# A change to a kernel

A Trainium2 kernel in raw Bass. Each change is traced through the code before it is run; then its result is given, and at the end why.

## The inputs

The reference program's inputs, by name, type and shape:

~~~text
x: float32 [3125, 256]
src: int32 [50000]
dst: int32 [50000]
edge_attr_16: float32 [50000, 16]
L0_gnn_mW1: float32 [528, 512]
L0_gnn_mb1: float32 [512]
L0_gnn_mW2: float32 [512, 256]
L0_gnn_mb2: float32 [256]
L0_gnn_uW1: float32 [512, 512]
L0_gnn_ub1: float32 [512]
L0_gnn_uW2: float32 [512, 256]
L0_gnn_ub2: float32 [256]
L1_gnn_W1: float32 [256, 256]
L1_gnn_b1: float32 [256]
L1_gnn_W2: float32 [256, 256]
L1_gnn_b2: float32 [256]
L1_gnn_W3: float32 [256, 256]
L1_gnn_b3: float32 [256]
~~~

## The kernel

This version passes the check below. Parts that the changes do not touch are left out, as marked.

~~~python
from contextlib import ExitStack
import concourse.bass as bass
from concourse import mybir
P = 128
ALU = mybir.AluOpType
ACT = mybir.ActivationFunctionType
AX = mybir.AxisListType
F32 = mybir.dt.float32
BF16 = mybir.dt.bfloat16
F16 = mybir.dt.float16
U16 = mybir.dt.uint16
F32R = mybir.dt.float32r
I32 = mybir.dt.int32
N = 3125
E = 50000
D = 256
HID = 512
EF = 16
# ... lines 19 to 27 left out
LASTC = E - FULLP * COLS
PADKEY = NW * P
WINS = NW + 1
CHK = 7
CW = 458
# ... lines 33 to 36 left out
PAIRS = E // (2 * P) + NW
NT = 2 * PAIRS
FREE = 2 * -(-E // (2 * P))
NS = -(-(-(-E // P) + NW * CHK) // 8) * 8
LT = NT + 2
BANKS = 4
HG = 5
KT = -(-NT // P)
# ... lines 45 to 50 stand in the diff
ROW = 2 + SPLITS * EF // 2
EW = SPLITS * EF
LC = 4
assert NT % LC == 0
CHUNK = 512
CHUNKS = N // CHUNK
PER = CHUNK // P
HEAVY = 4096
assert CHUNKS * CHUNK == (NW - 1) * P and E // HEAVY < P // 2 and TAIL <= P // 2
assert COLS * P >= E and COLS * P - E <= 2 * P and BLOCKS * CH == COLS and (NT - FREE) % 2 == 0 and CHK * CW >= NW * P
assert LEAD + 2 * NW + 1 < BLOCKS and BINS <= 256
def inside(t, n):
    return 0 <= t < n
def blocks_of(nc, eng, table, first, n):
    _, got = nc.values_load_multi_w_load_instructions(
        table[0:1, first:first + n], engines=[eng.engine], min_val=0, max_val=(NW - 1) * 2 * HID,
        skip_runtime_bounds_check_because="the map counts at most NW - 1 source blocks before a pair of tiles")
    return {first + k: w for k, w in enumerate(got)}
class Names:
# ... lines 70 to 73 left out
    def ps(self, name, shape, dt=F32):
        return self.stack.enter_context(self.nc.psum_tensor(name, shape, dt))
    def sem(self, name):
        return self.stack.enter_context(self.nc.semaphore(name))
class Chain:
    def __init__(self, eng, sem):
        self.eng, self.sem, self.n = eng, sem, 0
# ... lines 81 to 84 left out
def sort_and_embed(nc, io, dr, keep):
    TLAG = 3
    with ExitStack() as stack:
# ... lines 88 to 146 left out
        spread = late32[:, 2 * NS:2 * NS + 4 * P].rearrange("p (n q k) -> p n q k", n=2, q=2)
# ... lines 148 to 189 left out
        pT = g.ps("pT", [P, HID])
# ... lines 191 to 202 left out
        consts = g.sem("consts")
# ... lines 204 to 249 left out
        def _(sp):
# ... lines 251 to 259 left out
            def load_feat(m):
                if m >= 2:
                    sp.wait_ge(rest_ready, 2 * (m - 1))
                at = m * 2 * CH * EF
                sp.dma_start(feat[0:EVENP, m % 2, :, :].rearrange("p t f -> p (t f)"),
                             feat_rows[0:EVENP, at:at + 2 * CH * EF]).then_inc(feat_in[m % 2], 16)
                sp.dma_start(feat[EVENP:FULLP, m % 2, :, :].rearrange("p t f -> p (t f)"),
                             feat_rows[EVENP:FULLP, at:at + 2 * CH * EF]).then_inc(feat_in[m % 2], 16)
                size = 2 * CH * EF if m < LASTC // (2 * CH) else LASTC * EF - at
                if size > 0:
                    sp.dma_start(feat[FULLP:FULLP + 1, m % 2, :, :].rearrange("p t f -> p (t f)")[:, 0:size],
                                 feat_last[:, at:at + size]).then_inc(feat_in[m % 2], 16)
# ... lines 272 to 316 left out
        def _(pool):
# ... lines 318 to 325 left out
            nc.gpsimd.iota(step_i[:, :], [[1, NS]], base=0, channel_multiplier=0).then_inc(set_up, 1)
# ... lines 327 to 340 left out
        def _(act):
# ... lines 342 to 352 left out
            act.dma_start(we[:, :], io["L0_gnn_mW1"][2 * D:2 * D + EF, :]).then_inc(w_in, 16)
            act.dma_start(b1[:, :], io["L0_gnn_mb1"].rearrange("(p n) -> p n", p=1)).then_inc(w_in, 16)
            act.dma_start(uw1_h[:, :, :], io["L0_gnn_uW1"][0:D, :].rearrange("(k p) n -> p k n", p=P)).then_inc(u_in, 16)
# ... lines 356 to 359 left out
            def upper_parts(k):
# ... lines 361 to 365 left out
                nc.scalar.copy(hi3, e.unsqueeze(2).to_broadcast([P, CH, 3, EF])).then_inc(hi3_ready, 1)
# ... lines 367 to 389 left out
            for k in range(BLOCKS):
# ... lines 391 to 395 left out
                if odd == 1 and 0 <= s < NW:
# ... lines 397 to 400 left out
                    nc.scalar.copy(hT[:, s % 2, :], pT[:, 0:D]).then_inc(ht_ready, 1)
# ... lines 402 to 406 left out
                if odd == 0 and 0 <= s - 1 < NW:
                    w = s - 1
                    act.wait_ge(a_done, w + 1)
                    nc.scalar.copy(a_part(w, 0), pA[:, :]).then_inc(a_hi, 1)
                if odd == 1 and 0 <= s - 1 < NW:
# ... lines 412 to 417 left out
                    nc.scalar.copy(bst[:, w % 2, :], pB[:, :]).then_inc(b_ready, 1)
# ... lines 419 to 430 left out
        def _(dve):
# ... lines 432 to 447 left out
            for b in range(WINS):
                v.tensor_scalar(onehot_src[:, b, :], hi16[0][:, :], float(b), None, ALU.is_equal).then_inc(hist_ready, 1)
# ... lines 450 to 453 left out
            for c in range(CHK):
                v.tensor_scalar(onehot_ck[:, :, c, :], ck[:, :].rearrange("p (n j) -> p n j", j=2 * CH), float(c), None,
                                ALU.is_equal).then_inc(hist_ready, 1)
# ... lines 457 to 461 left out
            v.memset(ones[:, :], 1.0).then_inc(consts, 1)
            v.memset(X[:, CH, :, :], 0.0).then_inc(consts, 1)
# ... lines 464 to 478 left out
            for s in range(CH):
                v.scalar_tensor_tensor(out=share[:, s, :], in0=same_ck[:, :], scalar=earlier[:, s:s + 1],
                                       in1=before_ck[:, :], op0=ALU.mult, op1=ALU.add).then_inc(consts, 1)
            dve.wait_ge(consts, 2 + CH)
            def bins_of(k):
                if k >= 2:
                    dve.wait_ge(moved_on, k - 1)
                for j in range(CH):
                    v.tensor_scalar(U[:, k % 2, j, :], bin_iota[:, :], bin_f[:, k * CH + j:k * CH + j + 1], None,
                                    ALU.is_equal).then_inc(u_ready, 1)
# ... lines 489 to 509 left out
            v.tensor_copy(bin_iota[:, :], bins_i[:, :]).then_inc(consts, 1)
            v.tensor_scalar(before16[:, :], keep.iota[:, :], part[:, 0:1], None, ALU.is_gt).then_inc(consts, 1)
            dve.wait_ge(consts, 4 + CH)
            bins_of(0)
            v.tensor_scalar(upto16[:, :], keep.iota[:, :], part[:, 0:1], None, ALU.is_le).then_inc(consts, 1)
            v.tensor_copy(keep.iota16[:, :], keep.iota[:, :]).then_inc(consts, 1)
            v.tensor_scalar(keep.ident[:, :], keep.iota[:, :], part[:, 0:1], None, ALU.is_equal).then_inc(consts, 1)
            v.tensor_scalar(keep.ident16[:, :], keep.iota[:, :], part[:, 0:1], None, ALU.is_equal).then_inc(consts, 1)
            v.tensor_scalar(before_m[:, :], keep.iota[:, :], part[:, 0:1], None, ALU.is_gt).then_inc(consts, 1)
            v.tensor_copy(ck_row[:, :], ck_i[:, :, :].rearrange("p w c -> p (w c)")).then_inc(consts, 1)
            v.tensor_copy(step_f[:, :], step_i[:, :]).then_inc(consts, 1)
            dve.wait_ge(consts, 11 + CH)
# ... lines 522 to 545 left out
            def lower_parts(k):
                dve.wait_ge(mid2_ready, k + 1)
                f16 = ring16[:, k % RING, :, :]
                v.tensor_tensor(f16[:, :, 4 + 5 * EF:4 + 6 * EF], rest[:, k % 2, :, :],
                                f16[:, :, 4 + 3 * EF:4 + 4 * EF], ALU.subtract).then_inc(payload, 1)
            def targets_of(k):
# ... lines 552 to 557 left out
                for t in range(CH):
                    at = k * CH + t
# ... lines 560 to 565 left out
            def layer_norm():
# ... lines 567 to 573 left out
                v.tensor_tensor(we_part[2][:, :], we_r[:, :], we_part[1][:, :], ALU.subtract).then_inc(we_parts, 1)
# ... lines 575 to 579 left out
            LASTB = BUCKETS - 1
            HS = NS // 2
            def column(row, n, q):
                size = min(P, LASTB - n * P)
# ... lines 584 to 586 left out
            def ended_of(n):
                size = min(P, LASTB - n * P)
                link(v.tensor_scalar(ended[0:size, n, :], step_f[0:size, :], col[0:size, n, 0:1], None, ALU.is_ge))
            def spread_of(n, q):
                size = min(P, LASTB - n * P)
                link(v.tensor_scalar(spread[0:size, n, q, :], ones[0:size, :], col[0:size, n, q + 1:q + 2], None,
                                     ALU.mult))
            def tables(k):
# ... lines 595 to 645 left out
                if k == 20:
                    dve.sem_inc(tables_ready, 1)
                if k == 22:
                    dve.wait_ge(tables_done, 3)
                    link(v.tensor_scalar(keep.step_bucket[:, 0:HS], pH[0:1, 0:HS], 1.0, None, ALU.add))
                    v.tensor_copy(bucket_i[:, 0:HS], pH[0:1, 0:HS]).then_inc(tables_ready, 1)
                if k == 23:
                    dve.wait_ge(tables_done, 4)
                    link(v.tensor_scalar(keep.step_bucket[:, HS:NS], pH[0:1, 0:HS], 1.0, None, ALU.add))
                    v.tensor_copy(bucket_i[:, HS:NS], pH[0:1, 0:HS]).then_inc(tables_ready, 1)
                if 24 <= k < 26:
                    n = k - 24
                    dve.wait_ge(tables_done, 5 + n)
                    v.tensor_tensor(keep.step_tile[:, n * HS:(n + 1) * HS], pH[:, 0:HS],
                                    step_f[:, n * HS:(n + 1) * HS], ALU.add).then_inc(tables_ready, 1)
# ... lines 661 to 672 left out
            for k in range(BLOCKS):
# ... lines 674 to 689 left out
                if odd == 0 and 0 <= s - 1 < NW:
                    w = s - 1
                    dve.wait_ge(a_hi, w + 1)
                    v.tensor_tensor(a_part(w, 1), pA[:, :], a_part(w, 0).bitcast(F32), ALU.subtract).then_inc(a_lo, 1)
# ... lines 694 to 704 left out
        def _(pe):
            mm = nc.tensor.matmul
# ... lines 707 to 714 left out
            mm(sum_all, ones[0:HP, :], G[0:HP, :], start=True, stop=True).then_inc(sums_done, 1)
# ... lines 716 to 739 left out
            LASTB = BUCKETS - 1
            HS = NS // 2
            def step_row(n, q):
                for m in range(2):
                    size = min(P, LASTB - m * P)
# ... lines 745 to 747 left out
            def tables(k):
                if k == 6:
                    pe.wait_ge(tables_ready, 1)
                    mm(pH[:, 0:PAIRS], ones[0:NW - 1, :], ended_w, start=True, stop=True).then_inc(tables_done, 1)
# ... lines 752 to 774 left out
            for k in range(BLOCKS):
                if k == 0:
                    pe.wait_ge(base_copied, 1)
                    pe.wait_ge(consts, 4 + CH)
                    before(0)
                    pe.wait_ge(consts, 5 + CH)
                if k == 2:
                    pe.wait_ge(consts, 11 + CH)
# ... lines 783 to 821 left out
def edge_mlp(nc, io, dr, keep):
    with ExitStack() as stack:
# ... lines 824 to 826 left out
        GRP = 4
# ... lines 828 to 839 left out
        turned = g.sb("turned", [P, 2, 2 * P], F32R)
# ... lines 841 to 845 left out
        ub2 = g.sb("ub2", [P, D])
        iota_i = g.sb("iota_cw_i", [P, CW], I32)
        ends_after = g.sb("ends_after", [P, NW])
        pair_m = g.sb("pair_m", [P, KP])
        col_f = brow[:, 0:2, :].rearrange("p s n -> p (s n)")[:, 0:2 * NT].rearrange("p (q t) -> p q t", q=2)
        cols_i = keep.cols[:, :, :].rearrange("p t w -> p (t w)").bitcast(I32).rearrange("p (t w) -> p t w", w=2)
        pT32 = [g.ps(f"pTurn{n}", [P, HID]) for n in range(2)]
        pT = [t[:, :].bitcast(BF16) for t in pT32]
        pE = [g.ps(f"pEdge{n}", [P, 2 * HID]) for n in range(2)]
        pN = [g.ps(f"pNode{n}", [P, HID]) for n in range(2)]
        cols_copied = g.sem("cols_copied")
        rows_in = [g.sem(f"rows_in{n}") for n in range(LCS)]
        b_in = [g.sem(f"b_in{n}") for n in range(BR)]
        oh_ready = g.sem("oh_ready2")
        turn_done = g.sem("turn_done")
        turn_copied = g.sem("turn_copied")
        edge_done = g.sem("edge_done")
        pre_ready = g.sem("pre_ready")
# ... lines 864 to 868 left out
        ub_in = g.sem("ub_in")
        ub_added = g.sem("ub_added")
        ids_ready = g.sem("ids_ready")
# ... lines 872 to 877 stand in the diff
        @block.sync
        def _(sp):
            for m in range(QUADS):
                if m >= LCS:
                    sp.wait_ge(pre_ready, 2 * (m - LCS + 1))
# ... lines 883 to 887 left out
            sp.wait_ge(edge_done, PAIRS)
            sp.dma_start(keep.mw2, io["L0_gnn_mW2"].rearrange("(k p) n -> p k n", p=P)).then_inc(keep.w_in, 16)
            for half in range(2):
                sp.dma_start(keep.uw1[:, 2 * half:2 * half + 2, :],
                             io["L0_gnn_uW1"][D:2 * D, half * D:(half + 1) * D].rearrange("(k p) n -> p k n", p=P)
# ... lines 893 to 898 left out
        def _(pool):
            nc.gpsimd.iota(iota_i[:, :], [[1, CW]], base=0, channel_multiplier=0).then_inc(ids_ready, 1)
            for t in range(NT):
# ... lines 902 to 905 left out
                if t >= BR:
                    pool.wait_ge(pre_ready, (t - BR) // 2 + 1)
# ... lines 908 to 918 left out
            pool.wait_ge(pre_ready, (NT - BR) // 2 + 1)
            nc.gpsimd.tensor_copy(col_f[:, 0, :], keep.cols[:, :, 0]).then_inc(col_ready, 1)
            nc.gpsimd.tensor_copy(col_f[:, 1, :], cols_i[:, :, 1]).then_inc(col_ready, 1)
        @block.tensor
        def _(pe):
            mm = nc.tensor.matmul
            at = blocks_of(nc, pe, keep.pair_at, 0, GRP)
# ... lines 926 to 937 left out
            def edge(p):
                pe.wait_ge(turn_copied, p + 1)
                if p >= 2:
                    pe.wait_ge(pre_ready, p - 1)
                for n in range(2):
                    to = pE[p % 2][:, n * HID:(n + 1) * HID]
                    mm(to, turned_e[:, p % 2, n * P:(n + 1) * P], keep.we[:, :], start=True, stop=False)
                    for k in range(2):
                        last = mm(to, turned[:, p % 2, n * P:(n + 1) * P],
                                  keep.A[:, 2 * HID + k * HID:][:, bass.ds(at[p], HID)], start=False, stop=(k == 1))
                last.then_inc(edge_done, 1)
            def node(p):
# ... lines 950 to 953 left out
                mm(pN[p % 2][:, :], oh[:, q % OHQ, j, :].bitcast(F32), whole[:, p % WHOLE, :], start=True, stop=False)
                pe.wait_ge(upper_ready, p + 1)
                mm(pN[p % 2][:, :], oh[:, q % OHQ, j + 1, :], upper[:, p % SPLIT, :], start=False, stop=False)
# ... lines 957 to 976 stand in the diff
                    turn(i)
                if 0 <= i - 1 < PAIRS:
                    edge(i - 1)
# ... lines 980 to 986 stand in the diff
        def _(act):
            for i in range(PAIRS + 2):
                if i < PAIRS:
# ... lines 990 to 992 left out
                    nc.scalar.activation(turned[:, i % 2, :], pT[i % 2][:, 0:2 * P], ACT.Copy,
                                         accum_out=keep.pair_deg[:, i:i + 1])
                    nc.scalar.copy(turned_e[:, i % 2, :], pT[i % 2][0:EW, 2 * P:4 * P]).then_inc(turn_copied, 1)
                p = i - 2
                if p >= 0:
                    act.wait_ge(pre_ready, p + 1)
# ... lines 999 to 1002 left out
                    if p >= SPLIT:
                        act.wait_ge(node_done, p - SPLIT + 1)
# ... lines 1005 to 1021 stand in the diff
            v.memset(keep.sums[:, 0:HID], 0.0).then_inc(sums_ready, 1)
            at = {}
            def one_hots(q):
# ... lines 1025 to 1027 left out
                v.tensor_tensor(oh[:, q % OHQ, :, :], keep.iota[:, :].unsqueeze(1).to_broadcast([P, LC, P]),
                                rows[:, q % LCS, :, 0].unsqueeze(2).to_broadcast([P, LC, P]), ALU.is_equal
                                ).then_inc(oh_ready, 1)
            def add_target(p):
# ... lines 1032 to 1039 left out
                v.tensor_tensor(pre[:, p % 2, :], pE[p % 2][:, :],
                                brow[:, at_row:at_row + 2, :].rearrange("p t n -> p (t n)"), ALU.add
                                ).then_inc(pre_ready, 1)
# ... lines 1043 to 1049 left out
            def add_pair(p):
# ... lines 1051 to 1055 left out
                v.scalar_tensor_tensor(out=keep.sums[:, bass.ds(at[p], HID)],
                                       in0=keep.sums[:, bass.ds(at[max(p - 1, 0)], HID)],
                                       scalar=keep.going_on[:, p:p + 1], in1=pN[p % 2][:, :],
                                       op0=ALU.mult, op1=ALU.add).then_inc(sums_ready, 1)
            def constants():
                link = keep.link
                for m in range(KT):
                    v.tensor_scalar(keep.part_m[:, m:m + 1], keep.part[:, :], float(m * P), None, ALU.add
                                    ).then_inc(consts, 1)
                link(v.memset(keep.fresh[:, :], 0.0))
                v.tensor_copy(keep.fresh[:, CW:CW + P], keep.ident16[:, :]).then_inc(consts, 1)
                for m in range(KP):
# ... lines 1068 to 1070 left out
                    link(v.tensor_copy(keep.pair_w[:, m, 0:1], ends_after[:, 0:1]))
                    link(v.tensor_tensor(keep.pair_w[:, m, 1:NW], ends_after[:, 1:NW], ends_after[:, 0:NW - 1],
                                         ALU.subtract))
# ... lines 1074 to 1082 stand in the diff
                    one_hots(i // 2 + 1)
                if 0 <= i - 1 < PAIRS:
                    add_target(i - 1)
                if 0 <= i - 2 < PAIRS:
                    lower_part(i - 2)
                if 0 <= i - 4 < PAIRS:
                    add_pair(i - 4)
                if i == 0:
# ... lines 1091 to 1102 stand in the diff
        g = Names(nc, stack)
        SLOTS, OUTS = 8, 4
        GRP = 4
# ... lines 1106 to 1109 left out
        turned, fresh, iota_cw, pair_w, degT = keep.turned, keep.fresh, keep.iota_cw, keep.pair_w, keep.degT
        src_s = g.sb("src_s", [P, NS])
        dst_s = g.sb("dst_s", [P, NS])
        src_oh = g.sb("src_oh", [P, SLOTS, P], BF16)
        dst_oh = g.sb("dst_oh", [P, SLOTS, CW], BF16)
        rows = g.sb("c_rows", [P, OUTS, CW], U16)
        mb2 = g.sb("mb2", [P, D])
        late_u = g.sb("late_u", [P, 8, 2, D])
        low, mw2, uw1, uw2 = keep.low, keep.mw2, keep.uw1, keep.uw2
        agg, aggT = low[:, 16, D:2 * D], low[:, 17, D:2 * D]
        sT, uT = keep.spans[:, 0:HID], keep.spans[:, HID:2 * HID]
        stats = g.sb("stats3", [P, NW, 6])
        mv = g.sb("mv3", [P, NW, 2])
        std = g.sb("std3", [P, NW])
        pC = g.ps("pC", [P, BANKS * HID])
        bank = [pC[:, n * HID:(n + 1) * HID] for n in range(BANKS)]
        pS = g.ps("pS3", [P, HID])
# ... lines 1127 to 1134 stand in the diff
        dst_ready = g.sem("dst_ready")
        allowed = g.sem("allowed")
        step_done = g.sem("step_done")
# ... lines 1138 to 1140 left out
        deg_read = g.sem("deg_read")
# ... lines 1142 to 1155 left out
        def first_step(i, u):
            return min(NS, (i * UNITS + u) * NS // (TURNS * UNITS))
        def known_u(w):
            if w < 12:
                return low[:, 2 * w:2 * w + 2, 0:D]
            if w < 14:
                return low[:, 2 * w - 12:2 * w - 10, D:2 * D]
            if w < 17:
                return low[:, 2 * w - 10:2 * w - 8, D:2 * D]
            return late_u[:, w - 17, :, :]
        def with_loops(b):
            at = min(max(CW + (b % CHK) * CW - (b // CHK) * P, 0), CW + P)
            return fresh[:, at:at + CW]
# ... lines 1169 to 1176 stand in the diff
                    pool.wait_ge(step_done, s - SLOTS + 2)
                nc.gpsimd.tensor_scalar(src_oh[:, s % SLOTS, :], keep.iota16[:, :], src_s[:, s:s + 1], None,
                                        ALU.is_equal).then_inc(src_ready, 1)
        @block.vector
# ... lines 1181 to 1192 stand in the diff
                if s % SHARE == 0:
                    v.tensor_scalar(src_oh[:, s % SLOTS, :], keep.iota16[:, :], src_s[:, s:s + 1], None,
                                    ALU.is_equal).then_inc(src_own, 1)
                v.tensor_scalar(dst_oh[:, s % SLOTS, :], iota_cw[:, :], dst_s[:, s:s + 1], None, ALU.is_equal
                                ).then_inc(dst_ready, 1)
            made = 0
            for i in range(TURNS):
                for u in range(UNITS):
                    upto = min(NS, first_step(i, u) + AHEAD)
# ... lines 1202 to 1204 left out
                    if u == 0 and i < NW:
                        dve.wait_ge(st_done, i + 1)
                        if i >= 1:
# ... lines 1208 to 1215 stand in the diff
                        r = keep.resid[:, w, :]
                        v.tensor_tensor(r, r, pX[:, 0:D], ALU.add).then_inc(x_ready, 1)
                        dve.wait_ge(x_ready, w + 1)
                        v.bn_stats(stats[:, w, :], r).then_inc(stat_ready, 1)
                    if u == 4 and i < NW:
# ... lines 1221 to 1223 left out
                        else:
                            dve.wait_ge(deg_read, 1)
                            dve.wait_ge(w_in, 16 * 5)
                        v.scalar_tensor_tensor(out=agg[:, :], in0=mb2[:, :], scalar=keep.deg_src[:, i:i + 1],
                                               in1=pG[:, 0:D], op0=ALU.mult, op1=ALU.add).then_inc(agg_ready, 1)
                    if u == 7 and i < NW:
# ... lines 1230 to 1232 left out
                        v.tensor_copy(aggT[:, :], pG[:, D:2 * D]).then_inc(at_ready, 1)
# ... lines 1234 to 1254 left out
        def _(sp):
            sp.dma_start(mb2[:, :], io["L0_gnn_mb2"].partition_broadcast(P)).then_inc(w_in, 16)
            later = EARLY_U
            for s0 in range(0, NS, GRP):
                _, bucket = nc.values_load_multi_w_load_instructions(
                    keep.step_bucket[0:1, s0:s0 + GRP], engines=[sp.engine], min_val=1, max_val=BUCKETS)
                for j in range(GRP):
                    sp.wait_ge(zeroed, bucket[j])
# ... lines 1263 to 1290 stand in the diff
                    _, got = nc.values_load_multi_w_load_instructions(
                        keep.step_bank[0:1, s:s + GRP], engines=[pe.engine], min_val=0, max_val=(BANKS - 1) * HID,
                        skip_runtime_bounds_check_because="the low bits of a bucket's number, times a bank's size")
                    at.update(enumerate(got))
# ... lines 1295 to 1300 left out
                mm(pC[:, bass.ds(at[s % GRP], CW)], src_oh[:, s % SLOTS, :], dst_oh[:, s % SLOTS, :], start=False,
                   stop=False, skip_group_check=True).then_inc(step_done, 1)
            def message(i, half):
# ... lines 1304 to 1310 left out
                for k in range(2 * half, 2 * half + 2):
                    last = mm(pG[:, 0:D], sT[:, k * P:(k + 1) * P], mw2[:, k, :], start=(k == 0), stop=(k == 3))
                if half == 1:
                    last.then_inc(agg_done, 1)
            def hidden(w, m):
                if m == 0:
# ... lines 1317 to 1322 stand in the diff
                if m == 3:
                    last.then_inc(u_done, 1)
            def update(w, half):
                if half == 0:
                    pe.wait_ge(u_ready, w + 1)
# ... lines 1328 to 1334 stand in the diff
                    last.then_inc(x_done, 1)
            for i in range(TURNS):
                for u in range(UNITS):
                    if u == 0 and i < NW:
                        if i >= 1:
                            pe.wait_ge(st_ready, i)
                        for k in range(4):
# ... lines 1342 to 1347 stand in the diff
                        message(i, u - 3)
                    if u == 7 and i < NW:
                        pe.wait_ge(agg_ready, i + 1)
                        for k in range(2):
                            last = nc.tensor.transpose(pG[:, D + k * P:D + (k + 1) * P], agg[:, k * P:(k + 1) * P],
                                                       keep.ident[:, :])
                        last.then_inc(at_done, 1)
                    if 5 <= u <= 8 and 0 <= i - 1 < NW:
                        hidden(i - 1, u - 5)
                    for s in range(first_step(i, u), first_step(i, u + 1)):
# ... lines 1358 to 1370 stand in the diff
                end = act.value_load(keep.ends[0:1, b:b + 1], min_val=0, max_val=NS)
                act.wait_ge(step_done, end + 1)
                act.wait_ge(zeroed, b + 1)
                if b >= OUTS:
                    act.wait_ge(c_out[b % OUTS], 16 * (b // OUTS))
                nc.scalar.copy(rows[:, b % OUTS, :], bank[b % BANKS][:, 0:CW]).then_inc(copied, 1)
                act.wait_ge(copied, b + 1)
                if b + BANKS < BUCKETS:
                    nc.scalar.copy(bank[b % BANKS][:, 0:CW], with_loops(b + BANKS)).then_inc(zeroed, 1)
                act.dma_start(out[:, w, c * CW:(c + 1) * CW], rows[:, b % OUTS, :]).then_inc(c_out[b % OUTS], 16)
# ... lines 1381 to 1384 left out
def graph_layers(nc, io, dr, keep, out):
    with ExitStack() as stack:
# ... lines 1387 to 1391 left out
        PART = N // PARTS
# ... lines 1393 to 1398 left out
        rounded = g.sb("rounded", [P, PART], F32R)
# ... lines 1400 to 1494 left out
        def _(pool):
            pool.wait_ge(rank_used, 1)
            for win in range(NW):
                nc.gpsimd.tensor_scalar(pick[:, win, :], keep.iota[:, :], slot[:, win:win + 1], heavy[:, win:win + 1],
                                        ALU.is_equal, ALU.mult).then_inc(pick_ready, 1)
# ... lines 1500 to 1508 left out
        def _(dve):
# ... lines 1510 to 1534 left out
            def last_part(q):
                at = slice(q * PART, (q + 1) * PART)
# ... lines 1537 to 1541 left out
                v.scalar_tensor_tensor(out=F_last[:, at], in0=rounded[:, :].bitcast(F32), scalar=upper_half[:, 0:1],
                                       in1=last_rows[:, at], op0=ALU.mult, op1=ALU.add).then_inc(last_ready, 1)
# ... lines 1544 to 1559 left out
            def sum_tail(k):
# ... lines 1561 to 1564 left out
                v.tensor_tensor(z_tail[:, :], from_[0:TAIL, 0:D], z_low[:, :], ALU.add).then_inc(sum_ready, 1)
            def with_bias(k, win):
# ... lines 1567 to 1570 left out
                if k < L - 1:
                    if i >= 2:
                        dve.wait_ge(h_ready, NW + i - 1)
                    to, add = tmp[0:n, i % 2, :], bias[0:n, k, :]
                else:
                    dve.wait_ge(b3_added, win + 1)
                    to = add = keep.resid[0:n, win, :]
# ... lines 1578 to 1606 left out
        def _(act):
# ... lines 1608 to 1628 left out
            def read_chunk(k, c):
# ... lines 1630 to 1634 left out
                for half in range(2):
                    nc.scalar.copy(zT[:, m % 2, half, :], pO[m % 2][half][:, :]).then_inc(z_ready, 1)
            def read_tail(k):
# ... lines 1638 to 1641 left out
                nc.scalar.copy(z_low[:, :], from_[0:TAIL, D:2 * D]).then_inc(low_ready, 1)
# ... lines 1643 to 1685 left out
        def _(pe):
            mm = nc.tensor.matmul
            def heavy_ranks():
                pe.wait_ge(heavy_ready, 1)
                mm(pO[1][0][:, 0:NW], keep.before_m[:, :], heavy[:, :], start=True, stop=True)
                mm(pO[1][0][:, 32:32 + NW], keep.ones[:, :], heavy[:, :], start=True, stop=True).then_inc(picks_done, 1)
# ... lines 1692 to 1732 left out
            def tail(k):
# ... lines 1734 to 1739 left out
                to = pL if k == 0 else pP
# ... lines 1741 to 1750 left out
            def project(k, win):
# ... lines 1752 to 1760 left out
                for half in range(2):
                    if win == LASTW:
                        left = zT_tail[:, half, :]
                    else:
                        at = (win % PER) * P
# ... lines 1766 to 1791 left out
def build(nc, io, out):
    dr, keep = Store(), Store()
    with ExitStack() as stack:
        g = Names(nc, stack)
        keep.own = g.sem("dve_own")
# ... lines 1797 to 1800 left out
        keep.resid = g.sb("resid", [P, NW, D])
        keep.iota = g.sb("iota", [P, P])
        keep.iota16 = g.sb("iota16", [P, P], BF16)
        keep.ident = g.sb("ident", [P, P])
        keep.ident16 = g.sb("ident16", [P, P], BF16)
        keep.part = g.sb("part", [P, 1])
        keep.before_m = g.sb("before_m", [P, P])
        keep.ones = g.sb("ones", [P, P])
        keep.dis = g.sb("dis", [P, NW])
        keep.deg_src = g.sb("deg_src", [P, NW])
        keep.rstd = g.sb("rstd_k", [P, NW])
        keep.nmr = g.sb("nmr_k", [P, NW])
        keep.ends = g.sb("ends", [1, BUCKETS], I32)
        with ExitStack() as inner:
# ... lines 1815 to 1817 left out
            keep.step_tile = keep.steps[:, 2 * NS:3 * NS].bitcast(F32)
            keep.step_at = keep.steps[:, 3 * NS:4 * NS].bitcast(F32)
            keep.pair_at = k.sb("pair_at", [1, PAIRS], I32)
            keep.going_on = k.sb("going_on", [P, PAIRS])
# ... lines 1822 to 1827 left out
            with ExitStack() as parts:
                below = Names(nc, parts)
                below.sb("below", [P, 33 * HID])
                keep.rounded = below.sb("rounded_lists", [P, (2 * WINS - 33) * HID], F32R)
            with ExitStack() as high:
                more = Names(nc, high)
                keep.sums = more.sb("sums", [P, WINS * 2 * HID])
                keep.cols = more.sb("cols", [P, NT, 2])
                keep.pair_deg = more.sb("pair_deg", [P, PAIRS])
                keep.fresh = more.sb("fresh", [P, 2 * CW + P], BF16)
                keep.iota_cw = more.sb("iota_cw", [P, CW], F16)
                keep.pair_w = more.sb("pair_w", [P, KP, NW])
                keep.part_m = more.sb("part_m", [P, KT])
                keep.w_in = more.sem("w_in3")
                keep.h_in = [more.sem(f"h_in3_{n}") for n in range(2)]
                keep.low = keep.sums[:, 0:NW * 2 * HID].rearrange("p (w n) -> p w n", w=NW)[:, :, HID:2 * HID]
                keep.mw2, keep.uw2 = keep.low[:, 0:4, D:2 * D], keep.low[:, 4:8, D:2 * D]
                keep.uw1 = keep.low[:, 8:12, D:2 * D]
                keep.spans = keep.sums[:, NW * 2 * HID:WINS * 2 * HID]
                keep.turned = keep.rounded[:, 17 * HID:19 * HID].rearrange("p (q m k) -> p q m k", q=2, m=KT)
                keep.degT = keep.low[:, NW - 1, 0:KP * P].rearrange("p (m k) -> p m k", m=KP)
                keep.chosen = lambda m, n: keep.rounded[:, (4 * m + 2 * n) * HID:][:, 0:HS]
                edge_mlp(nc, io, dr, keep)
                build_and_update(nc, io, dr, keep)
        graph_layers(nc, io, dr, keep, out)
_INS = ["x", "src", "dst", "edge_attr_16", "L0_gnn_mW1", "L0_gnn_mb1", "L0_gnn_mW2", "L0_gnn_mb2", "L0_gnn_uW1",
# ... lines 1854 to 1870 left out
~~~

## The check

Each version is built for the chip and then run in the instruction-level simulator with its race detector on. The run must end, and the outputs must be finite and agree with the reference within bounds. A version can fail by a data race, a semaphore race, a deadlock, NaN or inf, wrong values, a read of memory that it has not written, or a refusal by the build. The simulator fills memory that was never written with NaN and refuses most reads of bytes that still belong to an earlier tile. The race detector takes semaphore waits and drains, with what follows from them, as order. Queue order serves between TensorE's matmuls and transposes, except in the row-tile case below; on another engine it does not order a compute instruction's write after an earlier compute instruction's read, whatever the distance. It also counts as data races, when nothing orders them, two engines on one PSUM bank and 32-partition quadrant, reads included; two matmuls from different row tiles of one tiling mode into one bank and quadrant; and two Pool instructions in which different Q7 cores both read or both write the same 16 partitions, the cores being counted from each operand's start partition. A wait on an engine's compute instruction covers its earlier compute instructions. Most reads of SBUF or PSUM bytes last written under another tensor's name are refused, padding included.

## Change 1, to the kernel above

~~~diff
--- before.py
+++ after.py
@@ -45,6 +45,8 @@
 KP = -(-PAIRS // P)
 HS = NS // 2
 EARLY_U = 4
+FIRST_KT = -(-HS // P)
+assert FIRST_KT <= KT
 RING = 4
 LEAD = 4
 SPLITS = 6
@@ -872,6 +874,9 @@
         col_ready = g.sem("col_ready")
         lists_done = g.sem("lists_done")
         lists_copied = g.sem("lists_copied")
+        degrees_done = g.sem("degrees_done")
+        degrees_copied = g.sem("degrees_copied")
+        first_gathered = g.sem("first_gathered")
         consts = g.sem("consts_e")
         chosen_ready = g.sem("chosen_ready")
         block = stack.enter_context(nc.Block(no_gpsimd_drain=True))
@@ -957,20 +962,36 @@
                 pe.wait_ge(lower_ready, p + 1)
                 mm(pN[p % 2][:, :], oh[:, q % OHQ, j + 1, :], lower[:, p % SPLIT, :], start=False, stop=True
                    ).then_inc(node_done, 1)
-            def turn_lists():
+            def turn_degrees():
                 pe.wait_ge(turn_copied, PAIRS)
-                pe.wait_ge(col_ready, 2)
-                for q in range(2):
-                    for m in range(KT):
-                        size = min(P, NT - m * P)
-                        nc.tensor.transpose(pT32[q][0:size, m * P:(m + 1) * P], col_f[:, q, m * P:m * P + size],
-                                            keep.ident[:, :])
-                pe.wait_ge(pre_ready, PAIRS - 1)
                 for m in range(KP):
                     size = min(P, PAIRS - m * P)
-                    last = nc.tensor.transpose(pE[0][0:size, m * P:(m + 1) * P], keep.pair_deg[:, m * P:m * P + size],
+                    last = nc.tensor.transpose(pT32[0][0:size, m * P:(m + 1) * P], keep.pair_deg[:, m * P:m * P + size],
                                                keep.ident[:, :])
+                last.then_inc(degrees_done, 1)
+            def turn_lists():
+                pe.wait_ge(col_ready, 2)
+                pe.wait_ge(pre_ready, PAIRS)
+                for m in range(KT):
+                    for q in range(2):
+                        size = min(P, NT - m * P)
+                        at = q * HID + m * P
+                        last = nc.tensor.transpose(pE[1][0:size, at:at + P], col_f[:, q, m * P:m * P + size],
+                                                   keep.ident[:, :])
                 last.then_inc(lists_done, 1)
+            def open_banks():
+                pe.wait_ge(degrees_copied, KP)
+                pe.wait_ge(consts, KT + 2)
+                for to in (pT32[0][:, 0:CW], pT32[1][:, 0:CW], pE[0][:, 0:CW], pE[0][:, HID:HID + CW]):
+                    mm(to, keep.fresh[:, 0:P], keep.fresh[:, 0:CW], start=True, stop=True)
+            def gather_first():
+                pe.wait_ge(lists_copied, 4)
+                pe.wait_ge(chosen_ready, FIRST_KT)
+                for q in range(2):
+                    for m in range(FIRST_KT):
+                        last = mm(pE[1][:, q * HID:q * HID + HS], keep.turned[:, q, m, :], keep.chosen(m, 0),
+                                  start=(m == 0), stop=(m == FIRST_KT - 1))
+                last.then_inc(first_gathered, 1)
             pe.wait_ge(sums_ready, 1)
             for i in range(PAIRS + 3):
                 if i < PAIRS:
@@ -980,7 +1001,12 @@
                 if 0 <= i - 3 < PAIRS:
                     node(i - 3)
                 if i == PAIRS:
+                    turn_degrees()
+                if i == PAIRS + 1:
                     turn_lists()
+                if i == PAIRS + 2:
+                    open_banks()
+                    gather_first()
                 if i % GRP == 0 and 0 < i < PAIRS:
                     at.update(blocks_of(nc, pe, keep.pair_at, i, min(GRP, PAIRS - i)))
         @block.scalar
@@ -1005,17 +1031,19 @@
                     nc.scalar.activation(upper[:, p % SPLIT, :], pre[:, p % 2, HID:2 * HID], ACT.Relu
                                          ).then_inc(upper_ready, 1)
             act.wait_ge(edge_done, PAIRS)
-            act.wait_ge(lists_done, 1)
-            for q in range(2):
-                full, size = KT - 1, NT - (KT - 1) * P
-                nc.scalar.copy(keep.turned[:, q, 0:full, :], pT32[q][:, 0:full * P].rearrange("p (m k) -> p m k", m=full)
-                               ).then_inc(lists_copied, 1)
-                nc.scalar.copy(keep.turned[0:size, q, full, :], pT32[q][0:size, full * P:KT * P]
-                               ).then_inc(lists_copied, 1)
+            act.wait_ge(degrees_done, 1)
             for m in range(KP):
                 size = min(P, PAIRS - m * P)
-                nc.scalar.copy(keep.degT[0:size, m, :], pE[0][0:size, m * P:(m + 1) * P]).then_inc(lists_copied, 1)
-            act.wait_ge(lists_copied, 4 + KP)
+                nc.scalar.copy(keep.degT[0:size, m, :], pT32[0][0:size, m * P:(m + 1) * P]).then_inc(degrees_copied, 1)
+            act.wait_ge(lists_done, 1)
+            full, size = KT - 1, NT - (KT - 1) * P
+            for q in range(2):
+                nc.scalar.copy(keep.turned[:, q, 0:full, :],
+                               pE[1][:, q * HID:q * HID + full * P].rearrange("p (m k) -> p m k", m=full)
+                               ).then_inc(lists_copied, 1)
+                nc.scalar.copy(keep.turned[0:size, q, full, :], pE[1][0:size, q * HID + full * P:q * HID + KT * P]
+                               ).then_inc(lists_copied, 1)
+            act.wait_ge(lists_copied, 4)
         @block.vector
         def _(dve):
             v = nc.vector
@@ -1074,9 +1102,8 @@
                 dve.wait_ge(ids_ready, 1)
                 v.tensor_copy(keep.iota_cw[:, :], iota_i[:, :]).then_inc(consts, 1)
             def choose(m):
-                for n in range(2):
-                    v.tensor_scalar(keep.chosen(m, n), keep.step_tile[:, n * HS:(n + 1) * HS], keep.part_m[:, m:m + 1],
-                                    None, ALU.is_equal).then_inc(chosen_ready, 1)
+                v.tensor_scalar(keep.chosen(m, 0), keep.step_tile[:, 0:HS], keep.part_m[:, m:m + 1], None,
+                                ALU.is_equal).then_inc(chosen_ready, 1)
             one_hots(0)
             for i in range(PAIRS + 5):
                 if i % 2 == 0 and i // 2 + 1 < QUADS:
@@ -1091,12 +1118,9 @@
                     constants()
                 if i == PAIRS + 1:
                     dve.wait_ge(consts, KT + 2)
-                    choose(0)
-                    choose(1)
-                if i == PAIRS + 2:
-                    choose(2)
-                    choose(3)
-            dve.wait_ge(chosen_ready, 2 * KT)
+                    for m in range(FIRST_KT):
+                        choose(m)
+            dve.wait_ge(chosen_ready, FIRST_KT)
             dve.wait_ge(sums_ready, PAIRS + 1)
 def build_and_update(nc, io, dr, keep):
     with ExitStack() as stack:
@@ -1127,8 +1151,8 @@
         pU = g.ps("pU3", [P, HID])
         pX = g.ps("pX3", [P, HID])
         pG = g.ps("pG3", [P, HID])
-        lists = [pS, pU, pG, pX]
         gathered = g.sem("gathered")
+        chosen_ready = g.sem("chosen_second")
         steps_ready = g.sem("steps_ready")
         src_ready = g.sem("src_ready")
         src_own = g.sem("src_own")
@@ -1169,8 +1193,10 @@
         block = stack.enter_context(nc.Block(no_gpsimd_drain=True))
         @block.gpsimd
         def _(pool):
-            pool.wait_ge(steps_ready, 3)
+            pool.wait_ge(steps_ready, 2)
             for s in range(NS):
+                if s == HS:
+                    pool.wait_ge(steps_ready, 4)
                 if s % SHARE == 0:
                     continue
                 if s >= SLOTS:
@@ -1181,12 +1207,8 @@
         def _(dve):
             v = nc.vector
             link = keep.link
-            dve.wait_ge(gathered, 1)
-            for n in range(2):
-                at = slice(n * HS, (n + 1) * HS)
-                v.tensor_tensor(dst_s[:, at], lists[2 + n][:, 0:HS], keep.step_at[:, at], ALU.subtract
-                                ).then_inc(steps_ready, 1)
-            dve.wait_ge(steps_ready, 3)
+            v.tensor_tensor(dst_s[:, 0:HS], pU[:, 0:HS], keep.step_at[:, 0:HS], ALU.subtract).then_inc(steps_ready, 1)
+            dve.wait_ge(steps_ready, 2)
             def one_hots(s):
                 if s >= SLOTS:
                     dve.wait_ge(step_done, s - SLOTS + 2)
@@ -1208,8 +1230,18 @@
                             dve.wait_ge(agg_done, i)
                         v.tensor_copy(sT[:, :], pS[:, :]).then_inc(st_ready, 1)
                     if u == 1 and i == 0:
-                        dve.wait_ge(gathered, 2)
+                        dve.wait_ge(gathered, 1)
                         v.tensor_copy(keep.deg_src[:, :], pX[:, 0:NW]).then_inc(deg_read, 1)
+                    if u == 2 and i == 0:
+                        for m in range(KT):
+                            v.tensor_scalar(keep.chosen(m, 1), keep.step_tile[:, HS:NS], keep.part_m[:, m:m + 1], None,
+                                            ALU.is_equal).then_inc(chosen_ready, 1)
+                    if u == 8 and i == 0:
+                        dve.wait_ge(gathered, 3)
+                        v.tensor_copy(src_s[:, HS:NS], pU[:, 0:HS]).then_inc(steps_ready, 1)
+                        v.tensor_tensor(dst_s[:, HS:NS], pX[:, HID - HS:HID], keep.step_at[:, HS:NS], ALU.subtract
+                                        ).then_inc(steps_ready, 1)
+                        dve.wait_ge(steps_ready, 4)
                     if u == 2 and 0 <= i - 2 < NW:
                         w = i - 2
                         dve.wait_ge(x_done, w + 1)
@@ -1263,28 +1295,27 @@
                     sp.sem_inc(allowed, 1)
                 if later < NW:
                     if later == 8:
-                        sp.wait_ge(gathered, 1)
+                        sp.wait_ge(gathered, 3)
                     sp.dma_start(known_u(later), dr.U[later, :, :].rearrange("p (b n) -> p b n", b=2)
                                  ).then_inc(h_in[0 if later < HG else 1], 16)
                     later += 1
         @block.tensor
         def _(pe):
             mm = nc.tensor.matmul
-            for n in range(BANKS):
-                last = mm(bank[n][:, 0:CW], fresh[:, 0:P], fresh[:, 0:CW], start=True, stop=True)
-            last.then_inc(step_done, 1)
-            for q in range(2):
-                for n in range(2):
-                    for m in range(KT):
-                        size = min(P, NT - m * P)
-                        last = mm(lists[2 * q + n][:, 0:HS], turned[0:size, q, m, :], keep.chosen(m, n)[0:size, :],
-                                  start=(m == 0), stop=(m == KT - 1))
-            last.then_inc(gathered, 1)
-            pe.wait_ge(steps_ready, 3)
+            pe.sem_inc(step_done, 1)
             for m in range(KP):
                 size = min(P, PAIRS - m * P)
                 last = mm(pX[:, 0:NW], degT[0:size, m, :], pair_w[0:size, m, :], start=(m == 0), stop=(m == KP - 1))
             last.then_inc(gathered, 1)
+            pe.wait_ge(steps_ready, 2)
+            def gather_second(q):
+                if q == 0:
+                    pe.wait_ge(chosen_ready, KT)
+                for m in range(KT):
+                    size = min(P, NT - m * P)
+                    last = mm(pU[:, 0:HS] if q == 0 else pX[:, HID - HS:HID], turned[0:size, q, m, :],
+                              keep.chosen(m, 1)[0:size, :], start=(m == 0), stop=(m == KT - 1))
+                last.then_inc(gathered, 1)
             at = {}
             def build_step(s):
                 if s % GRP == 0:
@@ -1317,6 +1348,8 @@
                     pe.wait_ge(at_ready, w + 1)
                     if w >= 1:
                         pe.wait_ge(u_ready, w)
+                    else:
+                        pe.wait_ge(steps_ready, 4)
                 for k in range(2):
                     last = mm(pU[:, m * P:(m + 1) * P], uw1[:, 2 * (m // 2) + k, (m % 2) * P:(m % 2 + 1) * P],
                               aggT[:, k * P:(k + 1) * P], start=(k == 0), stop=(k == 1))
@@ -1328,7 +1361,7 @@
                     if w >= 1:
                         pe.wait_ge(x_ready, w)
                     else:
-                        pe.wait_ge(deg_read, 1)
+                        pe.wait_ge(steps_ready, 4)
                 for k in range(2 * half, 2 * half + 2):
                     last = mm(pX[:, 0:D], uT[:, k * P:(k + 1) * P], uw2[:, k, :], start=(k == 0), stop=(k == 3))
                 if half == 1:
@@ -1342,6 +1375,8 @@
                             last = nc.tensor.transpose(pS[:, k * P:(k + 1) * P],
                                                        keep.sums[:, 2 * i * HID + k * P:2 * i * HID + (k + 1) * P], keep.ident[:, :])
                         last.then_inc(st_done, 1)
+                    if i == 0 and 5 <= u <= 6:
+                        gather_second(u - 5)
                     if 1 <= u <= 2 and 0 <= i - 2 < NW:
                         update(i - 2, u - 1)
                     if 3 <= u <= 4 and i < NW:
@@ -1358,13 +1393,9 @@
                         build_step(s)
         @block.scalar
         def _(act):
-            act.wait_ge(step_done, 1)
+            nc.scalar.copy(src_s[:, 0:HS], pS[:, 0:HS]).then_inc(steps_ready, 1)
             for b in range(BANKS):
                 nc.scalar.copy(bank[b][:, 0:CW], with_loops(b)).then_inc(zeroed, 1)
-            act.wait_ge(gathered, 1)
-            for n in range(2):
-                last = nc.scalar.copy(src_s[:, n * HS:(n + 1) * HS], lists[n][:, 0:HS])
-            last.then_inc(steps_ready, 1)
             out = dr.C.rearrange("(p w) n -> p w n", w=NW)
             for b in range(BUCKETS):
                 w, c = divmod(b, CHK)
~~~

### Trace

1. Hunks in order.
- Constants: `FIRST_KT` added.
- edge_mlp semaphores: `degrees_done`, `degrees_copied` and `first_gathered` added.
- PE: `turn_degrees` into pT32[0]. `turn_lists` into pE[1]. `open_banks` writes pT32[0], pT32[1] and both banks of pE[0]. `gather_first` writes pE[1].
- PE loop: these run at i = PAIRS, PAIRS+1 and PAIRS+2.
- ACT: degT is copied from pT32[0], `keep.turned` from pE[1].
- DVE: `choose` makes n = 0 only, FIRST_KT of them.
- build_and_update: `lists` goes, semaphore `chosen_second` comes. Pool waits for `steps_ready` 2, then 4 at s == HS.
- DVE: the first dst half comes from pU, `chosen(m, 1)` at u == 2, second halves at u == 8.
- SP: U load 8 waits for `gathered` 3.
- PE: the matmuls opening the banks go, `pe.sem_inc(step_done, 1)` comes, `gather_second` runs at u = 5, 6 of i = 0. `hidden` and `update` get first waits on `steps_ready` 4.
- ACT: src_s[0:HS] is copied from pS at the start.

2. Numbers. N = 3125 gives NW = 25 and WINS = 26. PAIRS = 195 + 25 = 220, NT = 440, KT = 4, KP = 2. NS: ceil(50000/128) = 391, plus 175 = 566, rounded up to 568. HS = 284, so FIRST_KT = 3 and the assert holds. HS = 284 floats fit one 512-column bank.

3. Does the end of edge_mlp still move? PE at i = 220 issues edge(219), node(217), then `turn_degrees`, which waits for `turn_copied` 220. ACT reaches that at its i = 219. At i = 221 `turn_lists` waits for `pre_ready` 220, from DVE's add_target(219) at its i = 220, which needs edge(219), already issued. At i = 222 node(219) is issued before `open_banks`, so ACT and DVE keep their inputs. `consts` KT+2 and `chosen_ready` 3 come from DVE up to i = 221, whose add_pair(217) needs node(217), issued at PE's i = 220. `lists_copied` 4 comes from ACT after its loop. No cycle shows.

4. PSUM hazards there. `turn_degrees` overwrites pT32[0] after `pe.wait_ge(turn_copied, PAIRS)`, so ACT's reads are over. `open_banks` writes pT32[0] after `pe.wait_ge(degrees_copied, KP)`, and pE[0] after the `pre_ready` 220 wait taken by `turn_lists`. `gather_first` overwrites pE[1] after `pe.wait_ge(lists_copied, 4)`. In order each time. Two groups in pE[1] lie in different banks (q*HID), so no `start` clears the other's bits.

5. Operands of `gather_first`: `keep.turned[:, q, m, :]` for m = 0..2 uses all 128 rows, and `full` = 3 blocks are copied on all rows. `keep.chosen(m, 0)` for m = 0..2 has been written. All of it is under `keep.rounded`, F32R. Legal and written. Whether a step below 284 can name a tile of 384 or more lies in left-out lines.

6. `first_gathered` has no printed wait. Do the readers in the next block come after the matmuls? Only the block's end stands between, and how `nc.Block(no_gpsimd_drain=True)` closes is not printed; its flag's name suggests that the other engines are drained. Not a fault to rest on.

7. Who reads the result? ACT opens build_and_update with `nc.scalar.copy(src_s[:, 0:HS], pS[:, 0:HS])`, and DVE with `pU[:, 0:HS]`. No printed instruction of this block writes pS or pU first. pS is `g.ps("pS3", [P, HID])`, a new tensor. By allocation order edge_mlp holds pTurn0 in bank 0, pTurn1 in 1, pEdge0 in 2-3, pEdge1 in 4-5, pNode in 6-7; the Trainium skill's PSUM page gives 8 banks of 2 KiB, so this fills PSUM. build_and_update holds pC in 0-3, pS in 4, pU in 5. The physical address matches: pE[1]'s halves are pS and pU. The name does not: those bytes were last written as pEdge1 and are read as pS3 and pU3. The check refuses most reads of "bytes last written under another tensor's name". Followed to a failure at the very first ACT and DVE instructions of the block.

8. The opened banks 0-3: here only the written-bits carry over. ACT writes `bank[b][:, 0:CW]` under pC before any step accumulates, gated by `sp.wait_ge(zeroed, ...)` and `allowed`. Data read by the accumulation is then pC's own. The bits stay set, as the PSUM page of the Trainium skill says that ScalarE writes neither set nor clear them. This part is sound.

9. Does `turned` survive until `gather_second` at u = 5? `keep.spans` is sums from NW*2*HID = 50*HID to 52*HID. `keep.rounded` starts after `below`, 33*HID wide, and sums reuses that base, so turned = rounded[17*HID:19*HID] is sums[50*HID:52*HID]. `sT` = spans[:, 0:HID] is therefore exactly turned q = 0, and uT is q = 1. At i = 0, u = 0, DVE does `v.tensor_copy(sT[:, :], pS[:, :])`. `gather_second(0)` waits for `chosen_ready` 4, which DVE posts at u == 2, after that copy. So the matmul surely reads sT's bytes, last written through sums, as rounded_lists. Another refusal; and if names did not matter, the second half of src_s would be wrong. The old code gathered everything before sT was written, so this is new.

10. Remaining overlaps. `chosen(0, 1)` is rounded from 2*HID, that is low[17] columns 0:284, and aggT is low[17] columns 256:512. aggT is written at u = 7 from pG transposes issued after `gather_second(1)`; its wait is left out. Load 8, into low[16:18], waits for `gathered` 3, after the second gather. These do not come first.

11. PE's `steps_ready` 2: one from ACT's src copy, one from DVE; 4 comes with the u == 8 pair. st_ready before message(0) is unaffected. `hidden(0)` runs at i = 1, after DVE's u == 8 of i = 0, so no cycle is visible.

12. Weighing. Step 7 is certain on every schedule and stands at the head of the block; step 9 is certain too, later and of the same kind. The unordered reading in step 6 is only possible and depends on the block's end. Wrong values would appear only if the run were allowed past both reads. The forecast is a refused read of bytes that still belong to another tensor, at the copy from pS or the subtraction from pU.

Verdict before the run: it reads memory that it has not written, or goes out of bounds (chance of passing: 4 in 100).

### Result

The version read memory that it had not written, or went out of bounds.

~~~text
RuntimeError: Attempt to read data for psum tensor pS3 (id: 13) accessed memory that's potentially conflicting with
  - pEdge1 (line 77, 
~~~

## Trying a fix

Step 7 found it: tensor pS3 (id 13) meets bytes named pEdge1; the message is cut after "line 77,". pS and pU need views of pE[1]'s own tensor, with pC's four banks unmoved. Step 9's sT overlap needs turned q = 0 elsewhere, and step 6's first_gathered a wait.

~~~diff
--- before.py
+++ after.py
@@ -854,5 +854,5 @@
         pT32 = [g.ps(f"pTurn{n}", [P, HID]) for n in range(2)]
         pT = [t[:, :].bitcast(BF16) for t in pT32]
-        pE = [g.ps(f"pEdge{n}", [P, 2 * HID]) for n in range(2)]
+        pE = [g.ps("pEdge0", [P, 2 * HID]), keep.gather_banks]
         pN = [g.ps(f"pNode{n}", [P, HID]) for n in range(2)]
         cols_copied = g.sem("cols_copied")
@@ -993,4 +993,5 @@
                                   start=(m == 0), stop=(m == FIRST_KT - 1))
                 last.then_inc(first_gathered, 1)
+                pe.wait_ge(first_gathered, 1)
             pe.wait_ge(sums_ready, 1)
             for i in range(PAIRS + 3):
@@ -1148,6 +1149,6 @@
         pC = g.ps("pC", [P, BANKS * HID])
         bank = [pC[:, n * HID:(n + 1) * HID] for n in range(BANKS)]
-        pS = g.ps("pS3", [P, HID])
-        pU = g.ps("pU3", [P, HID])
+        pS = keep.gather_banks[:, 0:HID]
+        pU = keep.gather_banks[:, HID:2 * HID]
         pX = g.ps("pX3", [P, HID])
         pG = g.ps("pG3", [P, HID])
@@ -1863,4 +1864,5 @@
             with ExitStack() as high:
                 more = Names(nc, high)
+                keep.gather_banks = more.ps("pEdge1", [P, 2 * HID])
                 keep.sums = more.sb("sums", [P, WINS * 2 * HID])
                 keep.cols = more.sb("cols", [P, NT, 2])
@@ -1876,5 +1878,6 @@
                 keep.uw1 = keep.low[:, 8:12, D:2 * D]
                 keep.spans = keep.sums[:, NW * 2 * HID:WINS * 2 * HID]
-                keep.turned = keep.rounded[:, 17 * HID:19 * HID].rearrange("p (q m k) -> p q m k", q=2, m=KT)
+                keep.turned = keep.rounded[:, 7 * HID:19 * HID].rearrange(
+                    "p (q m k) -> p q m k", q=2, m=6 * KT)[:, :, 5 * KT:6 * KT, :]
                 keep.degT = keep.low[:, NW - 1, 0:KP * P].rearrange("p (m k) -> p m k", m=KP)
                 keep.chosen = lambda m, n: keep.rounded[:, (4 * m + 2 * n) * HID:][:, 0:HS]
~~~

One tensor now spans both blocks, in banks 0-1, and the opened banks 2-5 are still pC's, so PSUM stays at eight banks. Turned q = 0 moves to rounded[12*HID:13*HID], the unused chosen(3, 0) place, overwritten only after gathered 3; q = 1 stays under uT. The risks are that written-bits may not carry to pC, that the sliced view may be refused, and that left-out waits assume the old order. A pass is somewhat likelier than not. Chance of passing: 66 in 100.

The patched version stopped with an error in the simulator.

~~~text
RuntimeError: Attempt to update semaphore #158 b3_added but uncleared and last updated by tables_done
~~~

### A second try, on top of the first

The pS3 refusal is gone: the message names graph_layers' b3_added, so the first cause held, and another fault now shows. Semaphore #158 is updated as b3_added while uncleared and last updated as tables_done, a name of sort_and_embed. Change 1 declares degrees_done, degrees_copied and first_gathered in edge_mlp and chosen_second in build_and_update, and removes none. Four more names shift the numbers given out afterwards; likely they now come round to numbers that sort_and_embed used, which the kernel's count had avoided. The allocator and b3_added's declaration are not printed. A repair can restore both scopes' counts. The three names fold into lists_done (1, 2, 3) and lists_copied (KP, then KP + 4), and chosen_second into deg_read (1 + KT). Each has one incrementing engine, in program order, so an uncounted increment follows the counted ones.

~~~diff
--- before.py
+++ after.py
@@ -875,7 +875,4 @@
         lists_done = g.sem("lists_done")
         lists_copied = g.sem("lists_copied")
-        degrees_done = g.sem("degrees_done")
-        degrees_copied = g.sem("degrees_copied")
-        first_gathered = g.sem("first_gathered")
         consts = g.sem("consts_e")
         chosen_ready = g.sem("chosen_ready")
@@ -969,5 +966,5 @@
                     last = nc.tensor.transpose(pT32[0][0:size, m * P:(m + 1) * P], keep.pair_deg[:, m * P:m * P + size],
                                                keep.ident[:, :])
-                last.then_inc(degrees_done, 1)
+                last.then_inc(lists_done, 1)
             def turn_lists():
                 pe.wait_ge(col_ready, 2)
@@ -981,10 +978,10 @@
                 last.then_inc(lists_done, 1)
             def open_banks():
-                pe.wait_ge(degrees_copied, KP)
+                pe.wait_ge(lists_copied, KP)
                 pe.wait_ge(consts, KT + 2)
                 for to in (pT32[0][:, 0:CW], pT32[1][:, 0:CW], pE[0][:, 0:CW], pE[0][:, HID:HID + CW]):
                     mm(to, keep.fresh[:, 0:P], keep.fresh[:, 0:CW], start=True, stop=True)
             def gather_first():
-                pe.wait_ge(lists_copied, 4)
+                pe.wait_ge(lists_copied, KP + 4)
                 pe.wait_ge(chosen_ready, FIRST_KT)
                 for q in range(2):
@@ -992,6 +989,6 @@
                         last = mm(pE[1][:, q * HID:q * HID + HS], keep.turned[:, q, m, :], keep.chosen(m, 0),
                                   start=(m == 0), stop=(m == FIRST_KT - 1))
-                last.then_inc(first_gathered, 1)
-                pe.wait_ge(first_gathered, 1)
+                last.then_inc(lists_done, 1)
+                pe.wait_ge(lists_done, 3)
             pe.wait_ge(sums_ready, 1)
             for i in range(PAIRS + 3):
@@ -1033,9 +1030,9 @@
                                          ).then_inc(upper_ready, 1)
             act.wait_ge(edge_done, PAIRS)
-            act.wait_ge(degrees_done, 1)
+            act.wait_ge(lists_done, 1)
             for m in range(KP):
                 size = min(P, PAIRS - m * P)
-                nc.scalar.copy(keep.degT[0:size, m, :], pT32[0][0:size, m * P:(m + 1) * P]).then_inc(degrees_copied, 1)
-            act.wait_ge(lists_done, 1)
+                nc.scalar.copy(keep.degT[0:size, m, :], pT32[0][0:size, m * P:(m + 1) * P]).then_inc(lists_copied, 1)
+            act.wait_ge(lists_done, 2)
             full, size = KT - 1, NT - (KT - 1) * P
             for q in range(2):
@@ -1045,5 +1042,5 @@
                 nc.scalar.copy(keep.turned[0:size, q, full, :], pE[1][0:size, q * HID + full * P:q * HID + KT * P]
                                ).then_inc(lists_copied, 1)
-            act.wait_ge(lists_copied, 4)
+            act.wait_ge(lists_copied, KP + 4)
         @block.vector
         def _(dve):
@@ -1154,5 +1151,4 @@
         pG = g.ps("pG3", [P, HID])
         gathered = g.sem("gathered")
-        chosen_ready = g.sem("chosen_second")
         steps_ready = g.sem("steps_ready")
         src_ready = g.sem("src_ready")
@@ -1237,5 +1233,5 @@
                         for m in range(KT):
                             v.tensor_scalar(keep.chosen(m, 1), keep.step_tile[:, HS:NS], keep.part_m[:, m:m + 1], None,
-                                            ALU.is_equal).then_inc(chosen_ready, 1)
+                                            ALU.is_equal).then_inc(deg_read, 1)
                     if u == 8 and i == 0:
                         dve.wait_ge(gathered, 3)
@@ -1312,5 +1308,5 @@
             def gather_second(q):
                 if q == 0:
-                    pe.wait_ge(chosen_ready, KT)
+                    pe.wait_ge(deg_read, KT + 1)
                 for m in range(KT):
                     size = min(P, NT - m * P)
~~~

Both scopes declare as many semaphores as the passing kernel, so the later numbers should fall as they did there. The folded counts are 1, 2, 3 on lists_done, KP and KP + 4 on lists_copied, and 1 + KT on deg_read; DVE's own deg_read wait for 1 still holds. The run reached graph_layers, which speaks for the two middle blocks. What stays open is a left-out use of a folded name, or wrong values seen only at the end. Chance of passing: 85 in 100.

The patched version passed the check.

The run confirms the patched version as a whole in the simulator; it was not run on a chip. It bears out the semaphore count, but how numbers are given out remains a guess about code not printed. The patch cures the read and keeps the early first gather and the late second one. By the allocation order, pC does not stay unmoved, as the first try first put it: it goes from banks 0-3 to 2-5, together with the opened tensors. The move of `turned` and the wait `pe.wait_ge(lists_done, 3)` were never tested alone; that wait may be more order than needed.

## Why change 1 failed

The rule is the check's own: most reads of bytes last written under another tensor's name are refused. Before the change the lists were gathered inside `build_and_update` into its own tensors, and ACT's copy stood behind `act.wait_ge(gathered, 1)`. One tensor over both blocks also guarantees the shared address, so it cures the handover rather than hiding it.

The second fault has a rule of its own, shown by the run: a semaphore that comes round under a new name while uncleared may not be updated. The kernel's old number of declarations apparently kept clear of that, and with it restored the version passed.

On a chip the refused read alone would likely return the gathered numbers, since pS would sit on pEdge1's first half, provided that the block's end orders the read after the gather. That placement is inferred, and nothing was run on a chip. The version was wrong for another reason too: `turned` for q = 0 is exactly `sT`, overwritten before `gather_second(0)`. The patched version moves it out of `keep.spans`.

The trace in hindsight. The forecast was right, and step 7 decided it. The recounts agree: 220 pairs, NT = 440, NS = 568, HS = 284, FIRST_KT = 3.

Step 9's overlap was never reached alone, since the first try already moved `turned`. Step 6's question stays open: the patched version waits for its last gather, so the pass does not show whether the block's end would order it. Step 5's doubt about tiles from 384 up is settled for the test's inputs by the pass, which also fits step 8's view of the opened banks. Step 10 leaned on a left-out wait. Step 1 listed the new semaphores, but the trace did not ask what four more names do to later blocks; that fault showed only once the read was cured.

To carry over. When a result is left in PSUM or SBUF for the next block, check that both blocks reach it through one allocation, not two tensors that merely share an address. Then check that operands of work moved later are not overwritten first, as `turned` was by `sT`. Count the semaphores that a change adds. Where a number may come round uncleared, an existing semaphore that only compute instructions raise can be reused for further compute increments, if each further increment is ordered after the waits for its lower counts or after the increments that those waits counted.
